# A change to a kernel

A Trainium2 kernel in raw Bass for eight cores. Each change is traced through the code before it is run; then its result is given, and at the end why.

## The inputs

From the reference program:

~~~python
kernel_name = 'mk_xattn_seq_d4_seqx_r8_eb9bf3'
~~~

The reference program's inputs, by name, type and shape, before any split over the cores:

~~~text
x: float32 [8, 100, 256]
ctx_1024: float32 [8, 1444, 128]
pos_1xS: int32 [1, 100]
mask_BxS2_bk0: bool [8, 1444]
mask_BxS_ik0: int32 [8, 100]
L0_xattn_ln_q_g: float32 [256]
L0_xattn_ln_q_b: float32 [256]
L0_xattn_Wq: float32 [256, 1024]
L0_xattn_Wkv: float32 [128, 2048]
L0_xattn_Wo: float32 [1024, 256]
L0_xattn_attn_gate: float32 [1]
L0_xattn_ln_ff_g: float32 [256]
L0_xattn_ln_ff_b: float32 [256]
L0_xattn_W1: float32 [256, 1024]
L0_xattn_W2: float32 [1024, 256]
L0_xattn_ff_gate: float32 [1]
L1_xattn_ln_in_w: float32 [256]
L1_xattn_ln_post_attn_w: float32 [256]
L1_xattn_ln_post_cross_w: float32 [256]
L1_xattn_v_qkv: float32 [256, 768]
L1_xattn_l_qkv: float32 [256, 768]
L1_xattn_v_dense: float32 [256, 256]
L1_xattn_l_dense: float32 [256, 256]
L1_xattn_cq_w: float32 [256, 128]
L1_xattn_ckv_w: float32 [128, 256]
L1_xattn_cdense_w: float32 [128, 256]
L1_xattn_v_gate: float32 [256, 688]
L1_xattn_v_up: float32 [256, 688]
L1_xattn_v_down: float32 [688, 256]
L1_xattn_l_gate: float32 [256, 688]
L1_xattn_l_up: float32 [256, 688]
L1_xattn_l_down: float32 [688, 256]
L2_xattn_W_mem: float32 [256, 128]
L2_xattn_W_gate: float32 [256, 512]
L2_xattn_b_gate: float32 [256]
L2_xattn_norm_w: float32 [256]
L3_xattn_W_mem: float32 [256, 128]
L3_xattn_W_gate: float32 [256, 512]
L3_xattn_b_gate: float32 [256]
L3_xattn_norm_w: float32 [256]
~~~

## The kernel

This version passes the check below. Parts that the changes do not touch are left out, as marked.

~~~python
import numpy as np
import concourse.bass as bass
from concourse import mybir
from contextlib import ExitStack
FP32 = mybir.dt.float32
FP32R = mybir.dt.float32r
U8 = mybir.dt.uint8
I32 = mybir.dt.int32
ALU = mybir.AluOpType
ACT = mybir.ActivationFunctionType
AX = mybir.AxisListType
CORES = 8
P = 128
S, D = 100, 256
C = D // P
SK, DM = 1444, 128
HEADS = 16
DH0 = 64
F0 = HEADS * DH0
M0 = F0 // P
HD1, CHD1 = 16, 8
FF1 = 688
FC1 = -(-FF1 // P)
BIG = 3.0e38
CAUSAL = 1.0e30
FMAX = 3.4e38
CHUNKS, FULL = 12, 10
TAIL = (SK - FULL * P) // 2
assert FULL * P + 2 * TAIL == SK
PIECES = [(0, 512), (512, 1024), (1024, SK)]
NP = len(PIECES)
def chunk_rows(c):
    return P if c < FULL else TAIL
def chunk_start(c):
    return c * P if c < FULL else FULL * P + (c - FULL) * TAIL
BLOCKS = [(P, 0, 4), (P, 4, 8), (P, 8, FULL), (TAIL, FULL, CHUNKS)]
UNITS0 = [[P] * 4, [P] * 3, [P] * 3, [P, P, HEADS * S - 12 * P]]
QUADS = 4
ROUNDS = HEADS // QUADS
HQ = P // QUADS
EARLY = (3, 2, 9)
RING = 3
FILL0 = (-1, -1, -1, 0, 1, 3, 5, 6, 7)
TILES1 = ROUNDS * CHUNKS
CVW = 2 * HQ - 2 * CHD1
AHEAD1 = CHUNKS + 3
STEP1 = 4
RING1 = 2 * STEP1
WIDE1 = 27
REST_SLOT = 2 * QUADS - 1
MAX_ROW = 3 * CHD1
FULL1 = QUADS * S // P
REST1 = QUADS * S - FULL1 * P
ROWS1 = [(0, u) for u in range(FULL1 + 1)] + [(None, FULL1)] + [(r, u) for r in range(1, ROUNDS) for u in range(FULL1)]
PIECES1 = NP * len(ROWS1)
LAST1 = [NP * (FULL1 + 1) - 1] + [NP * (FULL1 + 2 + r * FULL1) - 1 for r in range(1, ROUNDS)]
QP = 4
GU = [[0, 1, 2], [3, 4], [5]]
VEC = {n: k for k, n in enumerate(
    ["ln_q_g", "ln_q_b", "ln_ff_g", "ln_ff_b", "ln_in", "ln_cross", "ln_post", "n2", "n3", "b2", "b3"])}
SIGNS = 2 * len(VEC)
NVEC = SIGNS + 3 + ROUNDS
VAR_BANK = [1, 1, 1, 1, 7, 4, 4]
TOKEN_COL = {2: 0, 5: 1}
def build_layers(nc, ins, out):
    ctx = ExitStack()
    with ctx:
        def sb(name, shape, dt=FP32):
            return ctx.enter_context(nc.sbuf_tensor(name, shape, dt))
        def sem(name):
            return ctx.enter_context(nc.semaphore(name))
# ... lines 72 to 87 left out
        hmask4 = sb("hmask4", [P, QUADS])
# ... lines 89 to 92 left out
        negmin3 = sb("negmin3", [P, 8, NP])
# ... lines 94 to 106 left out
        qr = sb("qr", [P, 2, HEADS * S], FP32R)
# ... lines 108 to 117 left out
        wmem = sb("wmem", [P, 2, C, DM])
        wmemT = sb("wmemT", [P, 2, D])
        wgate = sb("wgate", [P, 2, 4, D])
        ps = ctx.enter_context(nc.psum_tensor("ps", [P, 8, 512], FP32))
        thi, tlo = split[:, 0:SK], split[:, SK:2 * SK]
        nhi, nlo = (split[:, 2 * SK + n * CHUNKS * DM:2 * SK + (n + 1) * CHUNKS * DM]
                    .rearrange("p (c d) -> p c d", c=CHUNKS) for n in range(2))
        kst = split[:, 0:ROUNDS * SK].rearrange("p (r k) -> p r k", r=ROUNDS)
        khi, klo = bias[:, :].bitcast(FP32R), early[:, 0:SK].bitcast(FP32R)
        qbd = outT[:, :].rearrange("p (m i t) -> p m i t", m=M0, i=2)
        qhi, qlo = qr[:, 0, :], qr[:, 1, :]
        qz = qr[:, 0, :].rearrange("p (r g q) -> p r g q", r=ROUNDS, g=QUADS)
        qrest = qr[:, 1, 1024:1024 + (ROUNDS - 1) * HQ * (ROUNDS - 1)].rearrange("p (r c) -> p r c", r=ROUNDS - 1)
        qf = qr[:, 0, :].rearrange("p (r c) -> p r c", r=ROUNDS)
        pthi, ptlo = pt[:, :, 0, :], pt[:, :, 1, :]
        unused = big8[:, :, :].rearrange("p m t -> p (m t)")[:, 0:3 * D].rearrange("p (n d) -> p n d", n=3)
        mask_u8 = wide[:, 6, 0:SK // 4].bitcast(U8)
        wq = early[:, 0:2048].rearrange("p (c n) -> p c n", c=C)
        wk0 = early[:, 2048:3072].rearrange("p (c n) -> p c n", c=M0)
        wv0 = early[:, 3072:4096]
        wo = early[:, 4096:6144].rearrange("p (c n) -> p c n", c=M0)
        w1 = early[:, 6144:8192].rearrange("p (c n) -> p c n", c=C)
        w2 = early[:, 8192:10240].rearrange("p (c n) -> p c n", c=M0)
        wgu = early[:, 0:5504].rearrange("p (g e c n) -> p g e c n", g=2, e=2, c=C)
        wdown = early[:, 5504:8576].rearrange("p (e c n) -> p e c n", e=2, c=FC1)
# ... lines 143 to 165 left out
        negs = diag[:, :, :].rearrange("p u k -> p (u k)").rearrange("p (n c) -> p n c", c=HQ)
        cqs = rbc[:, 0:ROUNDS * S]
        qsgn = big8[:, 0:4, :].rearrange("p r q -> p (r q)")
        qfin = big8[:, 4:8, :]
# ... lines 170 to 179 left out
        def vcol(name, c):
            return vec[:, 2 * VEC[name] + c:2 * VEC[name] + c + 1]
        token_of = vec[0:S, SIGNS:SIGNS + 1]
        q_lo_rows, q_sign = (vec[:, SIGNS + n:SIGNS + n + 1] for n in range(1, 3))
        def round_rows(r):
            return vec[:, SIGNS + 3 + r:SIGNS + 4 + r]
# ... lines 186 to 194 left out
        DENSE = ["q0", "o0", "f1", "f2", "qk", "rt", "vt", "d1", "cq", "cd", "gu", "dn",
# ... lines 196 to 199 left out
        ATT = ["q_mm", "q_hi", "q_lo", "t_hi", "t_lo", "n_hi", "n_lo", "bias", "s_mm", "s_neg", "nmax", "p_exp", "rden",
               "t_mm", "pt_hi", "pt_lo", "pv_mm", "rb_mm", "rb_sb", "o_ev", "c_mm", "c_ev"]
        A0 = {n: sem(f"a0_{n}") for n in ATT}
        A1 = {n: sem(f"a1_{n}") for n in ["q_z", "q_p", "s_mm", "smax", "nmax", "neg_t", "st_mm", "p_exp", "pv_mm",
                                          "pv_cp", "u_ok", "den_mm", "o_ev", "made"]}
# ... lines 205 to 211 left out
        AM = {l: {n: sem(f"a{l}_{n}") for n in ["s_mm", "nmax", "p_exp", "rden", "t_mm", "pt_a", "pt_v",
# ... lines 213 to 215 left out
        def wait(eng, s, n):
            if n > 0:
                eng.wait_ge(s, n)
        def unit_index(g, u):
            return sum(len(x_) for x_ in UNITS0[:g]) + u
        def unit_col(g, u):
            return P * unit_index(g, u)
        def slot0(g, u):
            return 4 * (g % 2) + u
        def plan0(k):
            if k == 0:
                pieces = [(1, u, j) for u in range(len(UNITS0[1])) for j in range(NP)]
                return list(zip(FILL0, pieces))
            if k == len(UNITS0) - 1:
                return []
            pieces = [(k + 1, u, j) for u in range(len(UNITS0[k + 1])) for j in range(NP)]
            n = len(pieces)
            return [(m * 8 // n, it) for m, it in enumerate(pieces)]
        EXPS = [4, 8, 9, 10]
        EXP_LAG = 1
        C0_STEP = 6
        RDEN0, RB0, COSSIN = 1, 8, 4
        def piece1(n):
            return *ROWS1[n // NP], n % NP
        def slot1(n):
            r, u = ROWS1[n // NP]
            return REST_SLOT if r is None else QUADS * (r % 2) + u
        def bank1(t):
            return 3 + t % RING if t < WIDE1 else (3 + t - WIDE1) % (2 * RING)
        STEPS1 = TILES1 // STEP1
        def pieces_by(t):
            return min(PIECES1, AHEAD1 + t + 1 + min(1, max(t, 0) // 4))
        def pieces1(t):
            return range(pieces_by(t - 1), pieces_by(t))
        NEG_STEP = {}
# ... lines 251 to 255 left out
        def _(sp):
            def ld(dst, src, s):
                sp.dma_start(dst, src).then_inc(load[s], 16)
# ... lines 259 to 293 left out
            def stack(r, n, part):
                for g in range(QUADS):
                    row, of = HQ * g + n * CHD1, HQ * g + r * CHD1
                    ld(kst[row:row + CHD1, r, :].bitcast(FP32), part[of:of + CHD1, :].bitcast(FP32), f"kst{r}")
            sp.wait_ge(k_one, 1)
            sp.wait_ge(k_hi, NP)
            stack(0, 0, khi)
            stack(0, 2, khi)
            sp.wait_ge(k_fin, NP)
            stack(0, 1, klo)
            for r in range(1, ROUNDS):
# ... lines 305 to 307 left out
            for r in range(ROUNDS):
                sp.wait_ge(load[f"kst{r}"], 16 * 3 * QUADS)
            for g in range(2):
                for e in range(2):
# ... lines 312 to 320 left out
        def _(pe):
            def mean():
                pe.wait_ge(load["x"], 16)
                pe.wait_ge(consts, 1)
                for c in range(C):
                    last = pe.matmul(ps[:, 0, 0:S], avg[:, :], x[:, c, :], start=c == 0, stop=c == C - 1)
                last.then_inc(mean_mm, 1)
            def var(n):
                pe.wait_ge(squared, n + 1)
                for c in range(C):
                    last = pe.matmul(ps[:, VAR_BANK[n], 0:S], avg[:, :], xn[:, c, :], start=c == 0, stop=c == C - 1)
                if n in TOKEN_COL:
                    for c in range(C):
                        last = pe.matmul(ps[0:S, VAR_BANK[n], P:P + 1], xn[:, c, :], avg[:, 0:1],
                                         start=c == 0, stop=c == C - 1)
                last.then_inc(var_mm, 1)
            def dense(dst, ops):
                for n, (w, v) in enumerate(ops):
                    last = pe.matmul(dst, w, v, start=n == 0, stop=n == len(ops) - 1)
                return last
            def k_piece(j):
                k0, k1 = PIECES[j]
                if j == 0:
                    pe.wait_ge(load["l1att"], 64)
                    pe.wait_ge(A0["s_neg"], NP * 13)
                pe.matmul(ps[:, j, 0:k1 - k0], wck[:, :], rawT[:, k0:k1], start=True, stop=True).then_inc(k_mm, 1)
            def cv_tile(t):
                if t == 2:
                    pe.wait_ge(fold_ok, 1)
                for c in range(4 * t, 4 * t + 4):
                    last = pe.matmul(ps[0:chunk_rows(c), 6 + t % 2, (c % 4) * DM:(c % 4 + 1) * DM],
                                     rawT[:, chunk_start(c):chunk_start(c) + chunk_rows(c)], wcv[:, :],
                                     start=True, stop=True)
                last.then_inc(cv_mm, 1)
            def keep_warm(n, bank):
                for _ in range(n):
                    pe.matmul(ps[:, bank, :], qlo[:, 0:P], qlo[:, 0:512], start=True, stop=True)
            def start_clock(n):
                for _ in range(n):
                    pe.matmul(ps[:, 7, 0:P], avg[:, :], ones[:, :], start=True, stop=True)
# ... lines 361 to 384 left out
            def s0_piece(g, u, j):
# ... lines 386 to 390 left out
                if n < NP:
                    pe.wait_ge(a["t_lo"], n + 1)
                wait(pe, a["s_neg"], n - NP + 1)
                dst = ps[0:m, j, 0:k1 - k0]
                for i, (w, v) in enumerate([(qhi, thi), (qhi, tlo), (qlo, thi)]):
                    last = pe.matmul(dst, w[:, col:col + m], v[:, k0:k1], start=i == 0, stop=i == 2)
                last.then_inc(a["s_mm"], 1)
            def t0_tile(k, c):
                tt = k * CHUNKS + c
                if c == 0:
                    pe.wait_ge(a["p_exp"], unit_index(k, len(UNITS0[k]) - 1) + 1)
                wait(pe, a["pt_lo"], tt - RING + 1)
                for u in range(len(UNITS0[k])):
                    last = pe.transpose(ps[0:chunk_rows(c), 3 + tt % RING, u * P:(u + 1) * P],
                                        wide[:, slot0(k, u), chunk_start(c):chunk_start(c) + chunk_rows(c)],
                                        ident[:, :])
                last.then_inc(a["t_mm"], 1)
            def pv0_tile(k, c):
                tt, kr, w = k * CHUNKS + c, chunk_rows(c), sum(UNITS0[k])
                for n, block_ in enumerate(BLOCKS):
                    if k == 0 and c == block_[1]:
                        pe.wait_ge(a["n_lo"], n + 1)
                if c == 0:
                    wait(pe, a["o_ev"], k)
                pe.wait_ge(a["pt_lo"], tt + 1)
                for i, (lh, rh) in enumerate([(nhi, pthi), (nhi, ptlo), (nlo, pthi)]):
                    last = pe.matmul(ps[:, 6, 0:w], lh[0:kr, c, :], rh[0:kr, tt % RING, 0:w],
                                     start=c == 0 and i == 0, stop=c == CHUNKS - 1 and i == 2)
                last.then_inc(a["pv_mm"], 1)
            def rb0(k):
                s = slot0(k, 0)
                pe.wait_ge(a["rden"], k + 1)
                wait(pe, a["rb_sb"], k)
                if k == 0:
                    pe.wait_ge(cossin_ok, 1)
                for u, rows in enumerate(UNITS0[k]):
                    last = pe.transpose(ps[:, 7, u * P:u * P + rows],
                                        rdn[0:rows, s + u:s + u + 1].to_broadcast([rows, P]), ident[0:rows, 0:rows])
                last.then_inc(a["rb_mm"], 1)
            def c0_heads(ns):
                for h in ns:
                    r, p_ = DH0 * (h % 2), h // 2
                    last = pe.matmul(ps[r:r + DH0, p_ // 4, (p_ % 4) * S:(p_ % 4 + 1) * S],
                                     wv0[:, h * DH0:(h + 1) * DH0], outT[:, h * S:(h + 1) * S], start=True, stop=True)
                return last
# ... lines 436 to 439 left out
            for k in range(len(UNITS0)):
# ... lines 441 to 443 left out
                for s in range(CHUNKS + 2):
# ... lines 445 to 460 left out
                    if k == len(UNITS0) - 1 and s == C0_STEP:
                        pe.wait_ge(load["wv0"], 32)
                        pe.wait_ge(a["o_ev"], k)
                        pe.wait_ge(k_fin, NP)
                        c0_heads(range(8)).then_inc(a["c_mm"], 1)
                        c0_heads(range(8, 12)).then_inc(a["c_mm"], 1)
            def o0_rows(first, end):
                for m in range(C):
                    for p_ in range(first, end):
                        last = pe.matmul(ps[:, 4 + m, 0:S], wo[:, p_, m * P:(m + 1) * P], big8[:, p_, :],
                                         start=p_ == 0, stop=p_ == M0 - 1)
                return last
# ... lines 473 to 502 left out
            cv_tile(1)
            def experts(w, c0, c1):
                return [(w[:, e, c, c0:c1], xe[:, e, c, :]) for e in range(2) for c in range(C)]
            var(2)
# ... lines 507 to 532 left out
            for n in range(4):
                pe.wait_ge(kbd_ok if n < 2 else kbd_p, n % 2 + 1)
                pe.matmul(ps[0:S, n, 0:4 * S], qk[:, n // 2, :], kbd[:, 4 * n:4 * n + 4, :], start=False, stop=True)\
                  .then_inc(sa_s, 1)
# ... lines 537 to 569 left out
                if r == 0:
                    last.then_inc(mm["cq"], 1)
                    var(3)
            last.then_inc(mm["cq"], 1)
            b = A1
            def s1_piece(n):
                r, u, j = piece1(n)
                k0, k1 = PIECES[j]
                if n == 0:
                    pe.wait_ge(b["q_z"], 1)
                    pe.wait_ge(load["kst0"], 16 * 3 * QUADS)
                elif r is None and j == 0:
                    pe.wait_ge(b["q_p"], 1 + 2 * ROUNDS)
                    for q in range(1, ROUNDS):
                        pe.wait_ge(load[f"kst{q}"], 16 * 3 * QUADS)
                wait(pe, b["smax"], n - NP + 1)
                if r is None:
                    for q in range(1, ROUNDS):
                        last = pe.matmul(ps[0:HQ * (ROUNDS - 1), j, 0:k1 - k0], qrest[:, q - 1, :], kst[:, q, k0:k1],
                                         start=q == 1, stop=q == ROUNDS - 1)
                else:
                    c0, c1 = u * P, min((u + 1) * P, QUADS * S)
                    last = pe.matmul(ps[0:c1 - c0, j, 0:k1 - k0], qf[:, r, c0:c1], kst[:, r, k0:k1], start=True, stop=True)
                last.then_inc(b["s_mm"], 1)
            def neg1_rows(first, count):
                for i in range(count):
                    last = pe.transpose(ps[0:HQ, 7, i * P:(i + 1) * P], negs[:, first + i, :], ident[:, :])
                last.then_inc(b["neg_t"], 1)
            def neg1(r):
                pe.wait_ge(b["nmax"], 1 if r == 0 else r + 2)
                if r == 0:
                    pe.wait_ge(fold_ok, 2)
                neg1_rows(0 if r == 0 else FULL1 + 2 + (r - 1) * FULL1, FULL1 + 1 if r == 0 else FULL1)
            def neg1_rest():
                pe.wait_ge(b["nmax"], 2)
                neg1_rows(FULL1 + 1, 1)
            def st1_tile(t):
                r, c = divmod(t, CHUNKS)
                kr, ks = chunk_rows(c), chunk_start(c)
                if c == 0:
                    pe.wait_ge(b["q_z"], 3 if r == 0 else r + 4)
                if t < WIDE1 + RING:
                    wait(pe, b["p_exp"], t - RING + 1)
                elif t < WIDE1 + 2 * RING:
                    pe.wait_ge(b["smax"], PIECES1)
                else:
                    pe.wait_ge(b["p_exp"], t - 2 * RING + 1)
                pe.matmul(ps[0:kr, bank1(t), 0:QUADS * S], kst[:, r, ks:ks + kr],
                          qz[:, r, :, :].rearrange("p g q -> p (g q)"), start=True, stop=True).then_inc(b["st_mm"], 1)
            def pv1_tile(t):
                r, c = divmod(t, CHUNKS)
                kr, w = chunk_rows(c), HQ // 2 * (r // 2)
                if t == 0:
# ... lines 623 to 628 left out
                    last = pe.matmul(ps[HQ * g:HQ * (g + 1), 6, 0:S], cvx[0:kr, c, g, w:w + HQ],
                                     pt32[0:kr, t % RING1, g * S:(g + 1) * S], start=c == 0, stop=c == CHUNKS - 1)
                last.then_inc(b["pv_mm"], 1)
            def den1(r):
                pe.wait_ge(b["pv_cp"], r + 1)
                pe.matmul(ps[:, 7, 0:S], densel[:, r, :], csum[:, r, :], start=r == 0, stop=r == ROUNDS - 1)\
                  .then_inc(b["den_mm"], 1)
            keep_warm(3, 3)
            cv_tile(2)
            for n in range(CHUNKS):
                s1_piece(n)
                keep_warm(1, 3)
            for n in range(CHUNKS, AHEAD1 - 1):
                s1_piece(n)
            neg1(0)
            s1_piece(AHEAD1 - 1)
            for p_ in range(STEPS1 + 1):
                if p_ < STEPS1:
                    for i in range(STEP1):
                        t = STEP1 * p_ + i
                        st1_tile(t)
                        for n in pieces1(t):
                            s1_piece(n)
                        if i == STEP1 - 2 and p_ == 0:
                            neg1_rest()
                        if i == STEP1 - 2 and p_ in NEG_STEP:
                            neg1(NEG_STEP[p_])
                if p_ > 0:
                    for t in range(STEP1 * (p_ - 1), STEP1 * p_):
                        pv1_tile(t)
                if p_ == STEPS1 - 2:
                    for r in range(ROUNDS - 1):
                        den1(r)
            den1(ROUNDS - 1)
            keep_warm(3, 5)
            pe.wait_ge(b["o_ev"], 1)
            for m in range(C):
# ... lines 666 to 672 left out
            def gu_batch(i):
                for g in range(2):
                    for m in GU[i]:
                        rows = min(P, FF1 - m * P)
                        k = (m - GU[i][0]) * S
                        last = dense(ps[0:rows, 2 * i + g, k:k + S],
                                     [(wgu[:, g, e, c, m * P:m * P + rows], xe[:, e, c, :])
                                      for e in range(2) for c in range(C)])
                    last.then_inc(mm["gu"], 1)
            def down_batch(i):
                pe.wait_ge(gu_v, i + 1)
                for c in GU[i]:
                    rows = min(P, FF1 - c * P)
                    for m in range(C):
                        for e in range(2):
                            last = pe.matmul(ps[:, 6 + m, 0:S], wdown[0:rows, e, c, m * P:(m + 1) * P],
                                             hexp[0:rows, e, c, :], start=c == 0 and e == 0,
                                             stop=c == FC1 - 1 and e == 1)
                return last
# ... lines 692 to 697 left out
            for l in (2, 3):
# ... lines 699 to 708 left out
                def gate_x(m):
                    for n in range(C):
                        pe.matmul(ps[:, 5 + 2 * m, 0:S], wgate[:, l - 2, n, m * P:(m + 1) * P], x[:, n, :],
                                  start=n == 0, stop=False)
# ... lines 713 to 717 left out
                for j, (k0, k1) in enumerate(PIECES):
                    pe.matmul(ps[0:S, j, 0:k1 - k0], qm, rawT[:, k0:k1], start=True, stop=True).then_inc(a_["s_mm"], 1)
                if l == 3:
                    pe.wait_ge(norm_ok, 2 * 3)
                    gate_x(0)
                gate_x(1)
                def transposes(j):
                    pe.wait_ge(a_["p_exp"], j + 1)
                    for c in range(4 * j, 4 * j + 4):
                        kr, ks = chunk_rows(c), chunk_start(c)
                        bank = 3 + j if j < 2 else 2 if c < FULL else 1
                        last = pe.transpose(ps[0:kr, bank, (c % 4) * S:(c % 4 + 1) * S], probs[:, ks:ks + kr],
                                            ident[0:S, 0:S])
                    last.then_inc(a_["t_mm"], 1)
                def pv(c0, c1):
                    for c in range(c0, c1):
                        kr = chunk_rows(c)
                        last = pe.matmul(ps[:, 6, 0:S], rawn[0:kr, c, :], ptm[0:kr, c * S:(c + 1) * S],
                                         start=c == 0, stop=c == CHUNKS - 1)
                    return last
# ... lines 738 to 762 left out
        def _(act):
            tables = [0]
            def table(func):
                act.activation(warm[:, tables[0]:tables[0] + 1], eps5[:, 0:1], func)
                tables[0] += 1
            def norm(n, then, centre=False, token=None):
                if centre:
                    act.wait_ge(centred, n + 1)
# ... lines 771 to 789 left out
            def k_hi_piece(j):
                k0, k1 = PIECES[j]
                act.wait_ge(k_mm, j + 1)
                act.activation(khi[:, k0:k1], ps[:, j, 0:k1 - k0], ACT.Copy).then_inc(k_hi, 1)
            def cv_out(t):
                act.wait_ge(cv_mm, t + 1)
                if t == 0:
                    act.wait_ge(A1["made"], 1)
                n = HQ // 2
                for k, (rows, c0, c1) in enumerate([(P, 0, 4)] if t < 2 else [(P, 0, 2), (TAIL, 2, 4)]):
                    bank = ps[0:rows, 6 + t % 2, :].rearrange("p (c g s d) -> p c g s d", c=4, g=QUADS, s=2)
                    for side in range(2):
                        last = act.activation(cvx[0:rows, 4 * t + c0:4 * t + c1, :, side * HQ:side * HQ + n],
                                              bank[:, c0:c1, :, side, :], ACT.Copy)
                    last.then_inc(cv_ok, 1)
# ... lines 805 to 814 left out
            def t0_hi(j):
                k0, k1 = PIECES[j]
                act.activation(thi[:, k0:k1], rawT[:, k0:k1], ACT.Copy).then_inc(a["t_hi"], 1)
            def q0_hi(xq):
                act.wait_ge(a["q_mm"], xq + 1)
                act.activation(qhi[:, 4 * S * xq:4 * S * (xq + 1)], ps[:, 4 + xq, 0:4 * S], ACT.Copy).then_inc(a["q_hi"], 1)
# ... lines 821 to 827 left out
            def p0_exp(g, u):
                s, m = slot0(g, u), UNITS0[g][u]
                act.wait_ge(a["nmax"], unit_index(g, u) + 1)
                act.activation(wide[0:m, s, :], wide[0:m, s, :], ACT.Exp, bias=negmax[0:m, s:s + 1], scale=-1.0,
                               accum_out=den[0:m, s:s + 1]).then_inc(a["p_exp"], 1)
            def pt0_hi(k, c):
                tt, kr, w = k * CHUNKS + c, chunk_rows(c), sum(UNITS0[k])
                wait(act, a["pv_mm"], tt - RING + 1)
                act.wait_ge(a["t_mm"], tt + 1)
                act.activation(pthi[0:kr, tt % RING, 0:w], ps[0:kr, 3 + tt % RING, 0:w], ACT.Copy).then_inc(a["pt_hi"], 1)
            def rb0_out(k):
                w = sum(UNITS0[k])
                wait(act, a["o_ev"], k)
                act.wait_ge(a["rb_mm"], k + 1)
                act.activation(rbc[:, 0:w], ps[:, 7, 0:w], ACT.Copy).then_inc(a["rb_sb"], 1)
            def c0_out(n, first, end):
                act.wait_ge(a["c_mm"], n)
                act.activation(big8[:, first:end, :], ps[:, first // 4, first % 4 * S:(first % 4 + end - first) * S]
                               .rearrange("p (m t) -> p m t", t=S), ACT.Copy).then_inc(a["c_ev"], 1)
# ... lines 847 to 919 left out
            def p1_exp(t):
                kr = chunk_rows(t % CHUNKS)
                wait(act, b["pv_mm"], t - RING1 + 1)
                act.wait_ge(b["st_mm"], t + 1)
                act.activation(pt32[0:kr, t % RING1, 0:QUADS * S], ps[0:kr, bank1(t), 0:QUADS * S], ACT.Exp)\
                   .then_inc(b["p_exp"], 1)
            def pv1_out(r):
                act.wait_ge(b["pv_mm"], CHUNKS * (r + 1))
                act.activation(csum[:, r, :], ps[:, 6, 0:S], ACT.Copy).then_inc(b["pv_cp"], 1)
# ... lines 929 to 967 left out
        def _(dve):
            steps = [0]
            def chain(ins_):
                steps[0] += 1
                ins_.then_inc(norm_step, 1)
                dve.wait_ge(norm_step, steps[0])
            def both(ap):
                return ap.unsqueeze(1).to_broadcast([P, C, S])
            def centre(n):
                dve.wait_ge(mean_mm, n + 1)
                dve.tensor_tensor(xc[:, :, :], x[:, :, :], both(ps[:, 0, 0:S]), ALU.subtract).then_inc(centred, 1)
            def norm(n, g, bvec=None, src=x, dst=xn):
                dve.wait_ge(std_ok, n + 1)
                chain(dve.reciprocal(rstd[:, :], rstd[:, :]))
                if bvec is not None:
# ... lines 983 to 986 left out
                    for c in range(C):
                        dve.tensor_scalar(xn[:, c, :], xn[:, c, :], vcol(bvec, c), None, ALU.add).then_inc(norm_ok, 1)
                    return
                for c in range(C):
                    dve.scalar_tensor_tensor(dst[:, c, :], src[:, c, :], vcol(g, c), rstd[:, :], ALU.mult, ALU.mult)\
                       .then_inc(norm_ok, 1)
            def operands(name, g):
                dve.wait_ge(ev[name], 1)
                dve.wait_ge(vm_ok, 3)
                for e, m in enumerate((vm, lm)):
                    for c in range(C):
                        last = dve.scalar_tensor_tensor(xe[:, e, c, :], x[:, c, :], vcol(g, c), m[:, :], ALU.mult, ALU.mult)
                last.then_inc(xe_l, 1)
            def deviations(n):
                dve.wait_ge(std_ok, n + 1)
                chain(dve.reciprocal(rstd[:, :], rstd[:, :]))
            def token_deviations(k):
                dve.wait_ge(tok_std, k + 1)
                dve.reciprocal(rtok[0:S, k:k + 1], rtok[0:S, k:k + 1]).then_inc(tok_ok, 1)
            def residual(name, bank, gcol=None):
                dve.wait_ge(mm[name], 1)
                if gcol is None:
                    dve.tensor_tensor(x[:, :, :], ps[:, bank:bank + 2, 0:S], x[:, :, :], ALU.add).then_inc(ev[name], 1)
                else:
                    dve.scalar_tensor_tensor(x[:, :, :], ps[:, bank:bank + 2, 0:S], tgate[:, gcol:gcol + 1], x[:, :, :],
                                             ALU.mult, ALU.add).then_inc(ev[name], 1)
            def k_lo_piece(j):
                k0, k1 = PIECES[j]
                dve.wait_ge(k_hi, j + 1)
                dve.tensor_tensor(klo[:, k0:k1], ps[:, j, 0:k1 - k0], khi[:, k0:k1].bitcast(FP32), ALU.subtract)\
                   .then_inc(k_fin, 1)
# ... lines 1018 to 1028 left out
            def t0_lo(j):
                k0, k1 = PIECES[j]
                dve.wait_ge(a["t_hi"], j + 1)
                dve.tensor_tensor(tlo[:, k0:k1], rawT[:, k0:k1], thi[:, k0:k1].bitcast(FP32), ALU.subtract)\
                   .then_inc(a["t_lo"], 1)
            def q0_lo(xq):
                c0, c1 = 4 * S * xq, 4 * S * (xq + 1)
                dve.wait_ge(a["q_hi"], xq + 1)
                dve.tensor_tensor(qlo[:, c0:c1], ps[:, 4 + xq, 0:4 * S], qhi[:, c0:c1].bitcast(FP32), ALU.subtract)\
                   .then_inc(a["q_lo"], 1)
# ... lines 1039 to 1042 left out
            def s0_neg(g, u, j):
# ... lines 1044 to 1052 left out
                dve.tensor_tensor_reduce(out=wide[0:m, s, k0:k1], in0=ps[0:m, j, 0:k1 - k0], in1=bias[0:m, k0:k1],
                                         scale=-1.0, scalar=FMAX, op0=ALU.add, op1=ALU.min,
                                         accum_out=negmin3[0:m, s, j:j + 1]).then_inc(a["s_neg"], 1)
                if j == NP - 1:
                    dve.wait_ge(a["s_neg"], n + 1)
                    dve.tensor_reduce(negmax[0:m, s:s + 1], negmin3[0:m, s, :], AX.X, ALU.min).then_inc(a["nmax"], 1)
            def r0den(g):
                s, e = slot0(g, 0), slot0(g, 0) + len(UNITS0[g])
                dve.wait_ge(a["p_exp"], unit_index(g, len(UNITS0[g]) - 1) + 1)
                wait(dve, a["rb_mm"], g)
                last_rows = UNITS0[g][-1]
                if last_rows < P:
                    dve.reciprocal(rdn[:, s:e - 1], den[:, s:e - 1])
                    dve.reciprocal(rdn[0:last_rows, e - 1:e], den[0:last_rows, e - 1:e]).then_inc(a["rden"], 1)
                else:
                    dve.reciprocal(rdn[:, s:e], den[:, s:e]).then_inc(a["rden"], 1)
            def pt0_lo(k, c):
                tt, kr, w = k * CHUNKS + c, chunk_rows(c), sum(UNITS0[k])
                dve.wait_ge(a["pt_hi"], tt + 1)
                dve.tensor_tensor(ptlo[0:kr, tt % RING, 0:w], ps[0:kr, 3 + tt % RING, 0:w],
                                  pthi[0:kr, tt % RING, 0:w].bitcast(FP32), ALU.subtract).then_inc(a["pt_lo"], 1)
            def o0_ev(k):
                w, c0 = sum(UNITS0[k]), unit_col(k, 0)
                dve.wait_ge(a["pv_mm"], (k + 1) * CHUNKS)
                dve.wait_ge(a["rb_sb"], k + 1)
                dve.tensor_tensor(outT[:, c0:c0 + w], ps[:, 6, 0:w], rbc[:, 0:w], ALU.mult).then_inc(a["o_ev"], 1)
            for u in range(len(UNITS0[0])):
                for j in range(NP):
# ... lines 1081 to 1118 left out
            dve.wait_ge(rope, 2)
            dve.tensor_tensor(qk[:, :, :], ropd, rotd[:, :, :], ALU.add).then_inc(rope, 1)
            dve.wait_ge(rope, 3)
            for n in range(2):
# ... lines 1123 to 1126 left out
            for n in range(4):
# ... lines 1128 to 1134 left out
                dve.tensor_tensor(sself[:, n, :].rearrange("p (h k) -> p h k", h=4), heads,
                                  smax[:, 4 * n:4 * n + 4].unsqueeze(2).to_broadcast([S, 4, S]), ALU.add).then_inc(sa_x, 1)
            for n in range(4):
                dve.wait_ge(sa_e, EXPS[n])
                dve.tensor_reduce(srec[:, 4 * n:4 * n + 4], sself[:, n, :].rearrange("p (h k) -> p h k", h=4), AX.X,
                                  ALU.add).then_inc(sa_den, 1)
            dve.wait_ge(sa_den, 4)
            dve.reciprocal(srec, srec).then_inc(sa_den, 1)
# ... lines 1143 to 1158 left out
            dve.scalar_tensor_tensor(qsgn[:, 0:S].bitcast(FP32R), ps[:, 5, 0:S], q_sign, rstd[:, :], ALU.mult, ALU.mult)
            chain(dve.tensor_tensor(cqs[:, 0:S], ps[:, 5, 0:S], rstd[:, :], ALU.mult))
            chain(dve.scalar_tensor_tensor(qfin[:, 0, :], cqs[:, 0:S], q_lo_rows, qsgn[:, 0:S], ALU.mult, ALU.add))
            dve.tensor_tensor(qz[:, 0, :, :], qfin[:, 0, :].unsqueeze(1).to_broadcast([P, QUADS, S]),
                              hmask4[:, :].unsqueeze(2).to_broadcast([P, QUADS, S]), ALU.mult).then_inc(b["q_z"], 1)
            dve.wait_ge(mm["cq"], 2)
            dve.tensor_tensor(cqs[:, S:ROUNDS * S].rearrange("p (r q) -> p r q", r=ROUNDS - 1),
                              ps[:, 4, S:ROUNDS * S].rearrange("p (r q) -> p r q", r=ROUNDS - 1),
                              rstd[:, :].unsqueeze(1).to_broadcast([P, ROUNDS - 1, S]), ALU.mult).then_inc(b["q_z"], 1)
            def s1_max(n):
                r, u, j = piece1(n)
                k0, k1 = PIECES[j]
                rows = HQ * (ROUNDS - 1) if r is None else REST1 if u == FULL1 else P
                dve.wait_ge(b["s_mm"], n + 1)
                dve.tensor_reduce(negmin3[0:rows, slot1(n), j:j + 1], ps[0:rows, j, 0:k1 - k0], AX.X, ALU.max)\
                   .then_inc(b["smax"], 1)
                if r is None and j == NP - 1:
                    dve.wait_ge(b["smax"], n + 1)
                    dve.tensor_reduce(negs[0:rows, FULL1 + 1, MAX_ROW:MAX_ROW + 1], negmin3[0:rows, REST_SLOT, :], AX.X, ALU.max,
                                      negate=True).then_inc(b["nmax"], 1)
                if n in LAST1:
                    first, count = n // NP - u, u + 1
                    if r == 0:
                        dve.wait_ge(b["made"], 2)
                    dve.wait_ge(b["smax"], n + 1)
                    dve.tensor_reduce(negs[:, first:first + count, MAX_ROW],
                                      negmin3[:, QUADS * (r % 2):QUADS * (r % 2) + count, :], AX.X, ALU.max, negate=True)\
                       .then_inc(b["nmax"], 1)
            def neg1_out(r):
                dve.wait_ge(b["neg_t"], 1 if r == 0 else r + 2)
                w = QUADS * S if r == 0 else FULL1 * P
                dve.tensor_tensor(qf[0:HQ, r, 0:w], ps[0:HQ, 7, 0:w], qf[0:HQ, r, 0:w].bitcast(FP32), ALU.add)\
                   .then_inc(b["q_z"], 1)
            def neg1_rest_out():
                dve.wait_ge(b["neg_t"], 2)
                rest = ps[0:HQ, 7, 0:HQ * (ROUNDS - 1)].rearrange("p (r c) -> p r c", c=HQ)[:, :, 0:REST1]
                dve.tensor_tensor(qf[0:HQ, 1:ROUNDS, FULL1 * P:QUADS * S], rest,
                                  qf[0:HQ, 1:ROUNDS, FULL1 * P:QUADS * S].bitcast(FP32), ALU.add).then_inc(b["q_z"], 1)
            def u1(r):
                dve.wait_ge(b["pv_cp"], r + 1)
                if r == 0:
                    dve.tensor_scalar(cT, csum[:, r, :], round_rows(r), None, ALU.mult).then_inc(b["u_ok"], 1)
                else:
                    dve.wait_ge(b["u_ok"], r)
                    dve.scalar_tensor_tensor(cT, csum[:, r, :], round_rows(r), cT, ALU.mult, ALU.add).then_inc(b["u_ok"], 1)
            for n in range(CHUNKS + 1):
                s1_max(n)
            neg1_out(0)
            for n in range(CHUNKS + 1, AHEAD1):
                s1_max(n)
            for p_ in range(STEPS1):
                for i in range(STEP1):
                    for n in pieces1(STEP1 * p_ + i):
                        s1_max(n)
                    if i == STEP1 - 2 and p_ == 0:
                        neg1_rest_out()
                    if i == STEP1 - 2 and p_ in NEG_STEP:
                        neg1_out(NEG_STEP[p_])
                if p_ > 1 and STEP1 * (p_ - 1) % CHUNKS == 0:
                    u1(STEP1 * (p_ - 1) // CHUNKS - 1)
            u1(ROUNDS - 1)
            dve.wait_ge(b["den_mm"], ROUNDS)
            chain(dve.reciprocal(rden1, ps[:, 7, 0:S]))
            dve.wait_ge(b["u_ok"], ROUNDS)
            dve.tensor_tensor(cT, cT, rden1, ALU.mult).then_inc(b["o_ev"], 1)
            residual("cd", 0)
            operands("cd", "ln_post")
            deviations(4)
# ... lines 1227 to 1229 left out
            for i, ms in enumerate(GU):
                rows, m0, m1 = min(P, FF1 - ms[0] * P), ms[0], ms[-1] + 1
                def tokens(ap):
                    return ap[0:rows].unsqueeze(1).to_broadcast([rows, len(ms), S])
                def bank(g):
                    return ps[0:rows, 2 * i + g, 0:len(ms) * S].rearrange("p (m t) -> p m t", t=S)
                dve.wait_ge(mm["gu"], 2 * i + 1)
                dve.tensor_tensor(gsilu[0:rows, m0:m1, :], bank(0), tokens(rstd[:, :]), ALU.mult).then_inc(gu_h, 1)
                dve.wait_ge(mm["gu"], 2 * i + 2)
                for e, re in enumerate((rv, rl)):
# ... lines 1240 to 1247 left out
            for l in (2, 3):
# ... lines 1249 to 1253 left out
                if l == 2:
                    dve.tensor_reduce(negmax[0:S, 0:1], negmin3[0:S, 0, :], AX.X, ALU.max, negate=True).then_inc(a_["nmax"], 1)
                else:
                    chain(dve.tensor_reduce(negmax[0:S, 1:2], negmin3[0:S, 0, :], AX.X, ALU.max, negate=True))
                    dve.wait_ge(tok_ok, 2)
                    dve.tensor_tensor(negmax[0:S, 0:1], negmax[0:S, 1:2], rtok[0:S, 1:2], ALU.mult).then_inc(a_["nmax"], 1)
                for j in range(2):
                    dve.wait_ge(a_["t_mm"], j + 1)
                    dve.tensor_copy(ptm[:, 4 * j * S:4 * (j + 1) * S], ps[:, 3 + j, 0:4 * S]).then_inc(a_["pt_v"], 1)
                dve.wait_ge(a_["p_exp"], NP)
                chain(dve.tensor_reduce(den[0:S, 0:1], den3[0:S, :], AX.X, ALU.add))
                dve.reciprocal(rdn[0:S, 0:1], den[0:S, 0:1]).then_inc(a_["rden"], 1)
# ... lines 1266 to 1274 left out
                dve.wait_ge(fuse, 2 * (l - 2) + 1)
                dve.tensor_tensor(fused[:, :, :], x[:, :, :], gate[:, :, :], ALU.add).then_inc(fuse, 1)
                dve.wait_ge(fuse, 2 * (l - 2) + 2)
                dve.tensor_tensor(xn[:, :, :], fused[:, :, :], fused[:, :, :], ALU.mult).then_inc(squared, 1)
# ... lines 1279 to 1282 left out
        def _(pool):
# ... lines 1284 to 1292 left out
            pool.wait_ge(load["mask"], 32)
            pool.tensor_scalar(bias[:, :], mask_u8, BIG, -BIG, ALU.mult, ALU.add).then_inc(a["bias"], 1)
            pool.wait_ge(load["ctx"], 32)
            for n, (rows, c0, c1) in enumerate(BLOCKS):
                pool.tensor_copy(nhi[0:rows, c0:c1, :], rawn[0:rows, c0:c1, :]).then_inc(a["n_hi"], 1)
                pool.wait_ge(a["n_hi"], n + 1)
                pool.tensor_tensor(nlo[0:rows, c0:c1, :], rawn[0:rows, c0:c1, :], nhi[0:rows, c0:c1, :].bitcast(FP32),
# ... lines 1300 to 1304 left out
            pool.wait_ge(pos_ok, 2)
            pool.tensor_tensor(pos_f, pos_f, pos_neg, ALU.add).then_inc(pos_ok, 1)
            pool.wait_ge(pos_ok, 3)
            pool.tensor_scalar(pos_f, pos_f, 0.0, float(S - 1), ALU.max, ALU.min).then_inc(pos_ok, 1)
            pool.wait_ge(pos_ok, 4)
            pool.wait_ge(load["consts"], 16)
            pool.tensor_scalar(onehot, pos_f[0:S, :], token_of, None, ALU.is_equal).then_inc(pos_ok, 1)
            pool.tensor_scalar(tt_one, tt_i, 1.0, None, ALU.is_equal).then_inc(vm_ok, 1)
            pool.wait_ge(vm_ok, 1)
            pool.tensor_tensor(vm[:, 0:S - 1], tt_one[:, 0:S - 1], tt_one[:, 1:S], ALU.mult).then_inc(vm_ok, 1)
            pool.wait_ge(vm_ok, 2)
            pool.tensor_scalar(lm[:, :], vm[:, :], -1.0, 1.0, ALU.mult, ALU.add).then_inc(vm_ok, 1)
            pool.wait_ge(load["l1att"], 64)
            for c in range(C):
# ... lines 1319 to 1324 left out
            pool.wait_ge(A0["pv_mm"], len(UNITS0) * CHUNKS)
            pool.memset(cvx[:, :, :, HQ // 2:HQ], 1.0).then_inc(A1["made"], 1)
            pool.memset(kst.bitcast(FP32), 1.0).then_inc(k_one, 1)
            pool.wait_ge(load["rot"], 48)
            pool.tensor_copy(ident_r, ident[0:S, 0:S])
# ... lines 1330 to 1332 left out
            pool.memset(qrest.bitcast(FP32), 0.0)
            pool.memset(negs, 0.0).then_inc(A1["made"], 1)
            pool.wait_ge(rope, 3)
            for n in range(2, 4):
                pool.tensor_tensor(kbd[:, 4 * n:4 * n + 4, :], qk[:, 2 + n // 2, :].unsqueeze(1).to_broadcast([P, 4, S]),
                                   hmask8[:, 4 * (n % 2):4 * (n % 2) + 4].unsqueeze(2).to_broadcast([P, 4, S]), ALU.mult)\
                    .then_inc(kbd_p, 1)
            b = A1
            pool.wait_ge(b["q_z"], 2)
            rest = slice(S, ROUNDS * S)
            pool.tensor_scalar(qsgn[:, rest].bitcast(FP32R), cqs[:, rest], q_sign, None, ALU.mult).then_inc(b["q_p"], 1)
            pool.wait_ge(b["q_p"], 1)
            pool.tensor_scalar(cqs[:, rest], cqs[:, rest], q_lo_rows, None, ALU.mult).then_inc(b["q_p"], 1)
            pool.wait_ge(b["q_p"], 2)
            pool.tensor_tensor(qfin[:, 1:ROUNDS, :].rearrange("p r q -> p (r q)"), cqs[:, rest], qsgn[:, rest], ALU.add)\
                .then_inc(b["q_p"], 1)
            pool.wait_ge(b["q_p"], 3)
            for r in range(1, ROUNDS):
                pool.tensor_tensor(qz[:, r, :, :], qfin[:, r, :].unsqueeze(1).to_broadcast([P, QUADS, S]),
                                   hmask4[:, :].unsqueeze(2).to_broadcast([P, QUADS, S]), ALU.mult).then_inc(b["q_p"], 1)
            pool.wait_ge(b["q_p"], 2 + ROUNDS)
            for r in range(1, ROUNDS):
                pool.tensor_copy(qrest[:, r - 1, HQ * (r - 1):HQ * (r - 1) + REST1],
                                 qf[:, r, FULL1 * P:QUADS * S].bitcast(FP32)).then_inc(b["q_p"], 1)
            pool.wait_ge(fold_mm, 2)
            for c in range(C):
                pool.tensor_scalar(wmem[:, 1, c, :], wmem[:, 1, c, :], vcol("n2", c), None, ALU.mult).then_inc(gfold, 1)
    return nc
def _columns(v):
    return v.reshape(C, P).T
def _chunks(w):
    return w.reshape(-1, P, w.shape[1]).transpose(1, 0, 2)
def _stacked(w):
    s = np.zeros((w.shape[0], ROUNDS, QUADS, HQ), w.dtype)
    heads = w.reshape(w.shape[0], QUADS, ROUNDS, CHD1).transpose(0, 2, 1, 3)
    for n in range(3):
        s[:, :, :, n * CHD1:(n + 1) * CHD1] = heads
    return s.reshape(w.shape[0], ROUNDS, P)
# ... lines 1371 to 1385 left out
        hmask4=(np.arange(P)[:, None] // HQ == np.arange(QUADS)[None]).astype(f),
        causal=np.where(np.tril(np.ones((S, S), bool)), f(0), f(-CAUSAL)).astype(f))
def kernel(**inputs):
# ... lines 1389 to 1418 left out
    for core in range(CORES):
# ... lines 1420 to 1423 left out
    aps = {n[3:]: nc.dram_tensor(n, v.shape, mybir.dt.from_np(v.dtype), kind="ExternalInput").ap()
           for n, v in maps[0].items()}
    out = nc.dram_tensor("out_xT", (P, C, S), FP32, kind="ExternalOutput").ap()
# ... lines 1427 to 1430 left out
~~~

## The check

Each version is built for the chip and then run in the instruction-level simulator with its race detector on. The run must end, and the outputs must be finite and agree with the reference within bounds. A version can fail by a data race, a semaphore race, a deadlock, NaN or inf, wrong values, a read of memory that it has not written, or a refusal by the build. The simulator fills memory that was never written with NaN and refuses most reads of bytes that still belong to an earlier tile.

## Change 1, to the kernel above

~~~diff
--- before.py
+++ after.py
@@ -46,14 +46,15 @@
 AHEAD1 = CHUNKS + 3
 STEP1 = 4
 RING1 = 2 * STEP1
-WIDE1 = 27
+WIDE1 = 24
 REST_SLOT = 2 * QUADS - 1
 MAX_ROW = 3 * CHD1
 FULL1 = QUADS * S // P
 REST1 = QUADS * S - FULL1 * P
-ROWS1 = [(0, u) for u in range(FULL1 + 1)] + [(None, FULL1)] + [(r, u) for r in range(1, ROUNDS) for u in range(FULL1)]
+ROWS1 = [(0, u) for u in range(FULL1)] + [(None, FULL1)] + [(r, u) for r in range(1, ROUNDS) for u in range(FULL1)]
 PIECES1 = NP * len(ROWS1)
-LAST1 = [NP * (FULL1 + 1) - 1] + [NP * (FULL1 + 2 + r * FULL1) - 1 for r in range(1, ROUNDS)]
+FIRST1 = [0] + [FULL1 + 1 + (r - 1) * FULL1 for r in range(1, ROUNDS)]
+LAST1 = [NP * (first + FULL1) - 1 for first in FIRST1]
 QP = 4
 GU = [[0, 1, 2], [3, 4], [5]]
 VEC = {n: k for k, n in enumerate(
@@ -127,7 +128,7 @@
         qbd = outT[:, :].rearrange("p (m i t) -> p m i t", m=M0, i=2)
         qhi, qlo = qr[:, 0, :], qr[:, 1, :]
         qz = qr[:, 0, :].rearrange("p (r g q) -> p r g q", r=ROUNDS, g=QUADS)
-        qrest = qr[:, 1, 1024:1024 + (ROUNDS - 1) * HQ * (ROUNDS - 1)].rearrange("p (r c) -> p r c", r=ROUNDS - 1)
+        qrest = qr[:, 1, 1024:1024 + ROUNDS * P].rearrange("p (r c) -> p r c", r=ROUNDS)
         qf = qr[:, 0, :].rearrange("p (r c) -> p r c", r=ROUNDS)
         pthi, ptlo = pt[:, :, 0, :], pt[:, :, 1, :]
         unused = big8[:, :, :].rearrange("p m t -> p (m t)")[:, 0:3 * D].rearrange("p (n d) -> p n d", n=3)
@@ -579,17 +580,19 @@
                     pe.wait_ge(b["q_z"], 1)
                     pe.wait_ge(load["kst0"], 16 * 3 * QUADS)
                 elif r is None and j == 0:
-                    pe.wait_ge(b["q_p"], 1 + 2 * ROUNDS)
+                    pe.wait_ge(b["q_p"], 3 + ROUNDS)
                     for q in range(1, ROUNDS):
                         pe.wait_ge(load[f"kst{q}"], 16 * 3 * QUADS)
+                elif r is not None and r > 0 and u == 0 and j == 0:
+                    pe.wait_ge(b["q_p"], 3 + ROUNDS + r)
                 wait(pe, b["smax"], n - NP + 1)
                 if r is None:
-                    for q in range(1, ROUNDS):
-                        last = pe.matmul(ps[0:HQ * (ROUNDS - 1), j, 0:k1 - k0], qrest[:, q - 1, :], kst[:, q, k0:k1],
-                                         start=q == 1, stop=q == ROUNDS - 1)
+                    for q in range(ROUNDS):
+                        last = pe.matmul(ps[:, j, 0:k1 - k0], qrest[:, q, :], kst[:, q, k0:k1],
+                                         start=q == 0, stop=q == ROUNDS - 1)
                 else:
-                    c0, c1 = u * P, min((u + 1) * P, QUADS * S)
-                    last = pe.matmul(ps[0:c1 - c0, j, 0:k1 - k0], qf[:, r, c0:c1], kst[:, r, k0:k1], start=True, stop=True)
+                    last = pe.matmul(ps[:, j, 0:k1 - k0], qf[:, r, u * P:(u + 1) * P], kst[:, r, k0:k1],
+                                     start=True, stop=True)
                 last.then_inc(b["s_mm"], 1)
             def neg1_rows(first, count):
                 for i in range(count):
@@ -599,15 +602,15 @@
                 pe.wait_ge(b["nmax"], 1 if r == 0 else r + 2)
                 if r == 0:
                     pe.wait_ge(fold_ok, 2)
-                neg1_rows(0 if r == 0 else FULL1 + 2 + (r - 1) * FULL1, FULL1 + 1 if r == 0 else FULL1)
+                neg1_rows(FIRST1[r], FULL1)
             def neg1_rest():
                 pe.wait_ge(b["nmax"], 2)
-                neg1_rows(FULL1 + 1, 1)
+                neg1_rows(FULL1, 1)
             def st1_tile(t):
                 r, c = divmod(t, CHUNKS)
                 kr, ks = chunk_rows(c), chunk_start(c)
                 if c == 0:
-                    pe.wait_ge(b["q_z"], 3 if r == 0 else r + 4)
+                    pe.wait_ge(b["q_z"], r + 4)
                 if t < WIDE1 + RING:
                     wait(pe, b["p_exp"], t - RING + 1)
                 elif t < WIDE1 + 2 * RING:
@@ -638,9 +641,10 @@
             for n in range(CHUNKS):
                 s1_piece(n)
                 keep_warm(1, 3)
+            neg1(0)
             for n in range(CHUNKS, AHEAD1 - 1):
                 s1_piece(n)
-            neg1(0)
+            neg1_rest()
             s1_piece(AHEAD1 - 1)
             for p_ in range(STEPS1 + 1):
                 if p_ < STEPS1:
@@ -649,8 +653,6 @@
                         st1_tile(t)
                         for n in pieces1(t):
                             s1_piece(n)
-                        if i == STEP1 - 2 and p_ == 0:
-                            neg1_rest()
                         if i == STEP1 - 2 and p_ in NEG_STEP:
                             neg1(NEG_STEP[p_])
                 if p_ > 0:
@@ -1168,16 +1170,15 @@
             def s1_max(n):
                 r, u, j = piece1(n)
                 k0, k1 = PIECES[j]
-                rows = HQ * (ROUNDS - 1) if r is None else REST1 if u == FULL1 else P
                 dve.wait_ge(b["s_mm"], n + 1)
-                dve.tensor_reduce(negmin3[0:rows, slot1(n), j:j + 1], ps[0:rows, j, 0:k1 - k0], AX.X, ALU.max)\
+                dve.tensor_reduce(negmin3[:, slot1(n), j:j + 1], ps[:, j, 0:k1 - k0], AX.X, ALU.max)\
                    .then_inc(b["smax"], 1)
                 if r is None and j == NP - 1:
                     dve.wait_ge(b["smax"], n + 1)
-                    dve.tensor_reduce(negs[0:rows, FULL1 + 1, MAX_ROW:MAX_ROW + 1], negmin3[0:rows, REST_SLOT, :], AX.X, ALU.max,
+                    dve.tensor_reduce(negs[:, FULL1, MAX_ROW:MAX_ROW + 1], negmin3[:, REST_SLOT, :], AX.X, ALU.max,
                                       negate=True).then_inc(b["nmax"], 1)
                 if n in LAST1:
-                    first, count = n // NP - u, u + 1
+                    first, count = FIRST1[r], FULL1
                     if r == 0:
                         dve.wait_ge(b["made"], 2)
                     dve.wait_ge(b["smax"], n + 1)
@@ -1186,14 +1187,15 @@
                        .then_inc(b["nmax"], 1)
             def neg1_out(r):
                 dve.wait_ge(b["neg_t"], 1 if r == 0 else r + 2)
-                w = QUADS * S if r == 0 else FULL1 * P
+                w = FULL1 * P
                 dve.tensor_tensor(qf[0:HQ, r, 0:w], ps[0:HQ, 7, 0:w], qf[0:HQ, r, 0:w].bitcast(FP32), ALU.add)\
                    .then_inc(b["q_z"], 1)
             def neg1_rest_out():
                 dve.wait_ge(b["neg_t"], 2)
-                rest = ps[0:HQ, 7, 0:HQ * (ROUNDS - 1)].rearrange("p (r c) -> p r c", c=HQ)[:, :, 0:REST1]
-                dve.tensor_tensor(qf[0:HQ, 1:ROUNDS, FULL1 * P:QUADS * S], rest,
-                                  qf[0:HQ, 1:ROUNDS, FULL1 * P:QUADS * S].bitcast(FP32), ALU.add).then_inc(b["q_z"], 1)
+                dve.wait_ge(b["q_p"], 2 + 2 * ROUNDS)
+                rest = ps[0:HQ, 7, 0:P].rearrange("p (r c) -> p r c", c=HQ)[:, :, 0:REST1]
+                dve.tensor_tensor(qf[0:HQ, :, FULL1 * P:QUADS * S], rest,
+                                  qf[0:HQ, :, FULL1 * P:QUADS * S].bitcast(FP32), ALU.add).then_inc(b["q_z"], 1)
             def u1(r):
                 dve.wait_ge(b["pv_cp"], r + 1)
                 if r == 0:
@@ -1201,17 +1203,18 @@
                 else:
                     dve.wait_ge(b["u_ok"], r)
                     dve.scalar_tensor_tensor(cT, csum[:, r, :], round_rows(r), cT, ALU.mult, ALU.add).then_inc(b["u_ok"], 1)
-            for n in range(CHUNKS + 1):
+            for n in range(LAST1[0] + 2):
                 s1_max(n)
             neg1_out(0)
+            for n in range(LAST1[0] + 2, CHUNKS + 1):
+                s1_max(n)
+            neg1_rest_out()
             for n in range(CHUNKS + 1, AHEAD1):
                 s1_max(n)
             for p_ in range(STEPS1):
                 for i in range(STEP1):
                     for n in pieces1(STEP1 * p_ + i):
                         s1_max(n)
-                    if i == STEP1 - 2 and p_ == 0:
-                        neg1_rest_out()
                     if i == STEP1 - 2 and p_ in NEG_STEP:
                         neg1_out(NEG_STEP[p_])
                 if p_ > 1 and STEP1 * (p_ - 1) % CHUNKS == 0:
@@ -1347,13 +1350,12 @@
             pool.tensor_tensor(qfin[:, 1:ROUNDS, :].rearrange("p r q -> p (r q)"), cqs[:, rest], qsgn[:, rest], ALU.add)\
                 .then_inc(b["q_p"], 1)
             pool.wait_ge(b["q_p"], 3)
+            for r in range(ROUNDS):
+                pool.tensor_scalar(qrest[:, r, HQ * r:HQ * r + REST1], qfin[:, r, FULL1 * P - (QUADS - 1) * S:S],
+                                   hmask4[:, QUADS - 1:QUADS], None, ALU.mult).then_inc(b["q_p"], 1)
             for r in range(1, ROUNDS):
                 pool.tensor_tensor(qz[:, r, :, :], qfin[:, r, :].unsqueeze(1).to_broadcast([P, QUADS, S]),
                                    hmask4[:, :].unsqueeze(2).to_broadcast([P, QUADS, S]), ALU.mult).then_inc(b["q_p"], 1)
-            pool.wait_ge(b["q_p"], 2 + ROUNDS)
-            for r in range(1, ROUNDS):
-                pool.tensor_copy(qrest[:, r - 1, HQ * (r - 1):HQ * (r - 1) + REST1],
-                                 qf[:, r, FULL1 * P:QUADS * S].bitcast(FP32)).then_inc(b["q_p"], 1)
             pool.wait_ge(fold_mm, 2)
             for c in range(C):
                 pool.tensor_scalar(wmem[:, 1, c, :], wmem[:, 1, c, :], vcol("n2", c), None, ALU.mult).then_inc(gfold, 1)
~~~

### Trace

1. Hunks in order.
 - Constants: `WIDE1` goes from 27 to 24. `ROWS1` loses the round-0 partial row (14 rows to 13). `FIRST1` is new and `LAST1` is rebuilt from it.
 - View: `qrest` grows from [P, 3, 96] to [P, 4, 128] inside `qr[:, 1]`.
 - `s1_piece`: the `q_p` thresholds change, the rest row multiplies all four rounds, and outputs have 128 rows (banks 0 to 2).
 - `neg1` and `neg1_rest`: `negs` indices, bank 7.
 - `st1_tile`: `q_z` threshold.
 - PE order: `neg1(0)` and `neg1_rest()` move before tile 0.
 - DVE: `s1_max` rows, `neg1_out` width, `neg1_rest_out` shape and wait, and loop order.
 - Pool: `qrest` is made from `qfin` and `hmask4` ahead of `qz`; the copies and the wait on 2+ROUNDS go.

2. Constants by hand. S=100, QUADS=4, so FULL1=3 and REST1=16. `ROWS1` has rows 0–2 for round 0, row 3 for the rest, 4–6 for round 1, 7–9 for round 2 and 10–12 for round 3. PIECES1=39. FIRST1=[0,4,7,10] and LAST1=[8,20,29,38], which are the last pieces of rows 2, 6, 9 and 12. Slots: rounds 0 and 2 take 0–2, rounds 1 and 3 take 4–6, the rest takes 7. The largest `negs` row is 12, against 13 before.

3. `qrest` range. It ends at 1024+4*128=1536, and a row of `qr` has 1600 elements, so it is in bounds. `keep_warm` reads `qlo[:, 0:512]`, which is disjoint. Does anything else live in columns 1312 to 1535 of `qr[:, 1]`, for example `ident_r`? The view definitions on lines 143 to 165 and 170 to 179 are left out, so this stays unseen. `pool.memset(qrest.bitcast(FP32), 0.0)` covers the enlarged view and comes after the wait for all of A0's `pv_mm`.

4. Contents of `qrest`. Old source: `qf[:, r, 384:400]`. Column 384 of the (g q) view is g=3, q=84. The new source is `qfin[:, r, 384-300:100]` = 84:100, 16 columns, times `hmask4[:, 3:4]`, the same product. Destination 32r to 32r+15 in block r, all other columns zero. Summed over q with `kst[:, q]`, output row 32r+i therefore receives only round r's score. Idle rows give 0, finite. Is `qfin[:, 0]` ready for Pool? It is written under DVE's `chain`, which waits for its completion, and both `q_z` increments follow; Pool waits for `q_z` 2. Both operands are SBUF, so Pool may read them, and the output goes to the FP32R view as `qsgn` does.

5. `q_p` counts: 1, 2, 3 for the q steps, 4–7 for `qrest`, 8–10 for `qz` rounds 1–3. The rest piece n=9 waits for 3+ROUNDS=7. Round r's first piece waits for 7+r: n=12 for 8, n=21 for 9, n=30 for 10. `neg1_rest_out` waits for 2+2*ROUNDS=10. All match. The removed Pool wait guarded the copy from `qf`, which is gone.

6. `nmax`: n=8 gives 1, n=11 gives 2, n=20, 29 and 38 give 3, 4 and 5. `neg1` waits for 1, then r+2; `neg1_rest` for 2. `neg_t` follows the same numbering. `q_z`: 1, 2, `neg1_out(0)` 3, rest 4, `neg1_out(r)` r+4. `st1_tile` waits for r+4, so round 0 waits for 4, which covers its columns 384:400 now added by the rest step.

7. Can the new order deadlock? PE issues pieces 0–11; piece 11 needs smax 9. DVE does n=0–9 first, needing s_mm up to 10, then blocks on neg_t 1. PE reaches `neg1(0)` with nmax 1 met at n=8; `made` 2 comes from Pool before its later waits. `fold_ok` 2 is raised in lines left out; no printed line ties it to a piece after 11. DVE resumes n=10, 11, 12. PE's pieces 12 and 13 need smax 10 and 11, both reachable. `neg1_rest` needs nmax 2 from n=11. DVE then needs neg_t 2, while PE's piece 14 needs smax 12, already met. Tile 0 needs q_z 4, which `neg1_rest_out` gives. No cycle.

8. Bank 7. `neg1_rest` overwrites columns 0:128 that `neg1_out(0)` reads. nmax 2 is raised at n=11, behind `neg1_out(0)` on DVE. The n=11 reduction also waits for smax 12. So the read is finished before the transpose starts.

9. Later rounds. `NEG_STEP` is filled in lines left out. With `pieces_by(t)` = 17+t from t=4, the last pieces come at t=4, 13 and 22. A `neg1` in steps 1, 3 and 5 would come at t=6, 14 and 22, at or after those pieces. The old points (t=7, 16, 25) would suit later steps, which are safe for the pieces too. Suppose `neg1_out(2)` sat as late as t=22: could `neg1(3)` overwrite it, since nmax 5 could precede it? In a step from 6 on, `st1_tile(24)` has first waited for q_z 6, which is that very read. Closed.

10. Does `neg1_rest_out` race with PE reads? It writes `qf[0:HQ, :, 384:400]`; pieces read only columns 0:384 or `qrest`. The first reader of 384:400 is `st1_tile`, behind q_z 4. Pool's `qz` writes precede it through q_p 10. `neg1_out(0)` rewrites columns that pieces 0–8 read, and nmax 1 rests on those maxima.

11. The transposed rest. `negs[:, 3, :]` has only column 24 non-zero, so bank 7 has row 24 filled. The view [32, 4, 32] cut to 16 matches `qf[0:HQ, :, 384:400]` as [32, 4, 16]. Row 24 meets `kst` row 24, left at 1.0 by the memset since the stack loads stop at row 23 of each quadrant. The old arithmetic is kept.

12. `WIDE1`=24. Tiles 24, 25, 26 take banks 3, 4, 5 and wait for p_exp t-2, which frees tiles 21–23. Tiles 27–29 take banks 0–2 and wait for smax 39; PE has issued all 39 by t=22 and DVE reduces them by the same index. Tile 30 takes bank 3, last used by tile 24, and waits for p_exp 25. ACT's `p1_exp` uses the same `bank1`. Bank 5 is last used by tile 44, and `keep_warm(3, 5)` follows `den1(3)`, whose pv_cp 4 needs `pv_mm` 48. `pv1_tile` is partly left out, but ACT copies `csum[:, 3]` in its own queue against those pv counts, and pv tile 47 consumes exp 47, after exp 44 on a FIFO engine.

13. `negmin3` reads: each round's three slots and slot 7 have all three j written over 128 partitions. Slot 3 is neither written nor read here any more. The next reader of slot 0, in layers 2 and 3, is not affected.

14. Weighing. Counts, banks, order and values all close in the printed lines. The riskiest new access is the wider `qrest`, memset and written out to column 1535 of `qr[:, 1]`; its bounds close, but an alias in the left-out views is not excluded. The riskiest ordering, bank 7 between `neg1_out(0)` and `neg1_rest`, is closed by `pe.wait_ge(b["nmax"], 2)`. The forecast is a pass, with wrong values from an unseen alias as the remaining risk.

Verdict before the run: it passes the check (chance of passing: 84 in 100).

### Result

The version passed the check.

## Why change 1 passed

A near version failed with a data race:

~~~text
RaceCondition: Single-core race (core 0)
READ(qr) without proper synchronization with prior op WRITE(qr) which is Pool instruction #49, but this READ is only synchronized with Pool instructions through #48.
Prior Instruction I-2899 :  PL TensorTensor out=[dt.float32r@qr_set+800:[[3200, 128], [1, 400]]] in=[dt.float32@big8_set+600:[[800, 128], [0, 4], [1, 100]], dt.float32@hmask4_set:[[4, 128], [1, 4], [0, 100]]] op=AluOpType.mult  update:S[a1_q_p]++1
[cut]
~~~

From that version to this one:

~~~diff
--- before.py
+++ after.py
@@ -1193,4 +1193,5 @@
             def neg1_rest_out():
                 dve.wait_ge(b["neg_t"], 2)
+                dve.wait_ge(b["q_p"], 2 + 2 * ROUNDS)
                 rest = ps[0:HQ, 7, 0:P].rearrange("p (r c) -> p r c", c=HQ)[:, :, 0:REST1]
                 dve.tensor_tensor(qf[0:HQ, :, FULL1 * P:QUADS * S], rest,
~~~

The sore point is the changed Pool order. `qrest` is now made at `q_p` 4 to 7, ahead of the `qz` rounds 1 to 3 at 8 to 10. The rest piece's wait for 3+ROUNDS = 7 therefore no longer covers `qz`. Before the change, Pool's wait for 2+ROUNDS = 6 and the PE wait for 1+2*ROUNDS = 9 ordered every `qz` write ahead of the rest scores, and so ahead of the DVE add.

In the passing version `dve.wait_ge(b["q_p"], 2 + 2 * ROUNDS)`, which is 10, restores that order before the add reads and rewrites `qf[0:HQ, :, FULL1 * P:QUADS * S]`.

The near version lacks only this line. There DVE has reduced piece 12, whose matmul waited for 3+ROUNDS+1 = 8, so it is ordered behind the round-1 write only. The message fits: offset 800 = 2*400 is the round-2 write of `qz`, Pool #49, and the read is covered through #48. The message does not name the reader; likely it is the add in `neg1_rest_out`. The rule, that another engine's write must be covered by a wait before a read, comes from the message; the counts come from the code.

The trace in hindsight. The forecast was right. Step 10 decided it: "Pool's `qz` writes precede it through q_p 10", with step 5's counts. Step 14 ranked the wider `qrest` and bank 7 as riskiest and did not mention this wait.

Step 1 is false in "`neg1(0)` and `neg1_rest()` move before tile 0": `neg1(0)` already stood before tile 0, and it moves ahead of piece 12. Only `neg1_rest()` leaves the tile loop.

Steps 3, 7, 9 and 12 rested partly on left-out lines (aliases of `qr`, `fold_ok`, `NEG_STEP`, `pv1_tile`). The pass settles those doubts for the simulator.

To carry over. When a producer's steps are reordered so that one consumer can start on a lower semaphore count, recount every other consumer that had been ordered through that first one, and check that it has its own wait for the writes that now come later, or is ordered behind another wait that covers them.
